# A change to a kernel

A Trainium2 kernel in raw Bass. Each change is traced through the code before it is run; then its result is given, and at the end why.

## The inputs

From the reference program:

~~~python
kernel_name = 'mk_sandwich_d1_jaxref_r8_a56e11'
_drawn_inputs = setup_inputs
def setup_inputs(seed: int=0):
    np.random.seed(seed)
    _w = jnp.asarray
    def _L0_attn_setup():
        import jax, jax.numpy as jnp
        import numpy as np
        DIM = 128
        BATCH = 4
        SEQ = 512
        key = jax.random.key(seed)
        ks = jax.random.split(key, 5)
        s = 1.0 / np.sqrt(DIM)
        x = jax.random.normal(ks[0], (BATCH, SEQ, DIM), dtype=jnp.float32)
        W_in = jax.random.uniform(ks[1], (DIM, DIM), jnp.float32, -s, s)
        b_in = jax.random.uniform(ks[2], (DIM,), jnp.float32, -s, s)
        W_out = jax.random.uniform(ks[3], (DIM, DIM), jnp.float32, -s, s)
        b_out = jax.random.uniform(ks[4], (DIM,), jnp.float32, -s, s)
        decay = jnp.float32(0.25)
        mix = jnp.float32(0.5)
        return {'x': x, 'W_in': W_in, 'b_in': b_in, 'W_out': W_out, 'b_out': b_out, 'decay': decay, 'mix': mix}
    _L0_attn_in = _L0_attn_setup()
    def _L0_ffn_setup():
        import jax, jax.numpy as jnp
        import numpy as np
        E = 8
        TOPK = 2
        D = 128
        F = 512
        B, S = (2, 64)
        def _gmm(x, W, expert_onehot):
            return jnp.einsum('te,td,edf->tf', expert_onehot, x, W)
        key = jax.random.key(seed)
        k1, k2, k3, k4, k5 = jax.random.split(key, 5)
        scale_d = 1.0 / np.sqrt(D)
        scale_f = 1.0 / np.sqrt(F)
        return {'inputs': jax.random.normal(k1, (B, S, D), jnp.float32), 'gate_kernel': jax.random.normal(k2, (D, E), jnp.float32) * scale_d, 'w0': jax.random.normal(k3, (E, D, F), jnp.float32) * scale_d, 'w1': jax.random.normal(k4, (E, D, F), jnp.float32) * scale_d, 'wo': jax.random.normal(k5, (E, F, D), jnp.float32) * scale_f}
    _L0_ffn_in = _L0_ffn_setup()
    _d = {'L0_attn_x': _L0_attn_in['x'], 'L0_attn_W_in': _L0_attn_in['W_in'], 'L0_attn_b_in': _L0_attn_in['b_in'], 'L0_attn_W_out': _L0_attn_in['W_out'], 'L0_attn_b_out': _L0_attn_in['b_out'], 'L0_attn_decay': _L0_attn_in['decay'], 'L0_attn_mix': _L0_attn_in['mix'], 'L0_ffn_gate_kernel': _L0_ffn_in['gate_kernel'], 'L0_ffn_w0': _L0_ffn_in['w0'], 'L0_ffn_w1': _L0_ffn_in['w1'], 'L0_ffn_wo': _L0_ffn_in['wo']}
    _x0 = _d['L0_attn_x']
    _d['L0_attn_x'] = jax.random.normal(jax.random.fold_in(jax.random.key(seed), 1), (8, 512, 128), dtype=_x0.dtype)
    del _x0
    return _d
def setup_inputs(seed=0):
    import zlib
    import numpy as np
    out = dict(_drawn_inputs(seed))
    spreads = {}
    factors = {}
    for name, (base, spread) in spreads.items():
        noise = np.random.default_rng([zlib.crc32(name.encode()), seed]).standard_normal(out[name].shape)
        drawn = base * np.exp(spread * noise) if base else spread * noise
        out[name] = jnp.asarray(drawn.astype(out[name].dtype))
    for name, factor in factors.items():
        out[name] = (out[name] * factor).astype(out[name].dtype)
    return out
~~~

## The kernel

This version passes the check below. Parts that the changes do not touch are left out, as marked.

~~~python
from contextlib import ExitStack
import concourse.bass as bass
from concourse import mybir
F32 = mybir.dt.float32
F32R = mybir.dt.float32r
BF16 = mybir.dt.bfloat16
I32 = mybir.dt.int32
U32 = mybir.dt.uint32
ALU = mybir.AluOpType
ACT = mybir.ActivationFunctionType
AX = mybir.AxisListType
P = 128
B, S, D = 8, 512, 128
E, F, K = 8, 512, 2
T = B * S
G = S // P
FC = F // P
EPS = 1e-5
REGION = T + P
ROW = D + 2
TILES = T * K // P + E - 1
SPARE = TILES - T * K // P
NO_PAIR = 2 * K * T
WCOLS = E * F
W_CHUNKS = WCOLS // D
BIAS_ROWS = 96
STEP = 8
PHASES = B - 1
FULL_TILES = STEP * (PHASES - 1)
LAST_TILES = TILES - FULL_TILES
OLD_TILES = FULL_TILES + STEP + E - 1
ROUNDS = range(-4, PHASES - 1)
RING = 16
Y_SLOTS = 4
PAIRS = 4
ROOT1, ROOT2, ROOT3 = 5, 4, 3
W_SPLITS = 8
GROUPS = ((0, 1), (1, 3), (3, 5), (5, 7), (7, 8))
def sandwich_kernel(nc, x_in, w_in_in, b_in_in, w_out_in, b_out_in, decay_in, mix_in,
                    gate_in, w0_in, w1_in, wo_in, out):
    ctx = ExitStack()
    with ctx:
        def sb(name, shape, dt=F32):
            return ctx.enter_context(nc.sbuf_tensor("sb_" + name, shape, dt))
        def sem(name):
            return ctx.enter_context(nc.semaphore(name))
        def pair(name, shape, dt=F32):
            return [sb(f"{name}{n}", shape, dt) for n in range(2)]
        expert_rows = nc.dram_tensor("expert_rows", [E * REGION + SPARE * P, ROW], F32)
        pair_rows = nc.dram_tensor("pair_rows", [T * K, D], F32)
# ... lines 51 to 83 left out
        pad_row = sb("pad_row", [P, ROW])
        stats1, stats2, stats3 = (pair(f"stats{n}_", [P, G, 6]) for n in (1, 2, 3))
        mv1, mv2, mv3 = (pair(f"mv{n}_", [P, G, 2]) for n in (1, 2, 3))
        sd1, sd2, sd3 = (pair(f"sd{n}_", [P, G]) for n in (1, 2, 3))
        rs1, rs2, rs3 = (pair(f"rs{n}_", [P, G]) for n in (1, 2, 3))
        nm1, nm3 = (pair(f"nm{n}_", [P, G]) for n in (1, 3))
        nm2 = sb("nm2", [P, B * G])
        early = sb("early", [P, 6 * S])
# ... lines 92 to 123 left out
        skipped = sb("skipped", [P, LAST_TILES])
        tile_expert = sb("tile_expert", [P, TILES])
        tile_chunk_i = sb("tile_chunk_i", [P, TILES], I32)
        tile_row_i = sb("tile_row_i", [P, TILES], I32)
        pad_start_i = sb("pad_start_i", [P, E], I32)
        taken_rows = sb("taken_rows", [P, RING, ROW])
        y_rows = [sb(f"y_rows{n}", [P, D]) for n in range(Y_SLOTS)]
        not_first = sb("not_first", [P, PAIRS])
        y_pair = pair("y_pair", [P, PAIRS], I32)
        x_hi, x_lo = pair("x_hi", [P, P], F32R), pair("x_lo", [P, P], F32R)
        gatedT = pair("gatedT", [P, F])
        silu = [w_raw[:, n * F:(n + 1) * F] for n in (0, 1)]
        gated = [w_raw[:, n * F:(n + 1) * F] for n in (2, 3)]
        pair_cols = G * K * D
        pairs_in = [w_raw[:, 4 * F + n * pair_cols:4 * F + (n + 1) * pair_cols] for n in range(5)]
        pairs_in += [early[:, n * pair_cols:(n + 1) * pair_cols] for n in range(2)]
        pairs_in += [w_raw[:, 4 * F + 5 * pair_cols:4 * F + 6 * pair_cols]]
        def pairs_of(first, end):
            if first in (5, 6):
                return early[:, (first - 5) * pair_cols:(end - 5) * pair_cols]
            at = 4 * F + min(first, 5) * pair_cols
            return w_raw[:, at:at + (end - first) * pair_cols]
        def pair_tile(n, k):
            at = (n % G * K + k) * D
            return pairs_in[n // G][:, at:at + D]
        stats4 = sb("stats4", [P, B * G, 6])
        mv4 = sb("mv4", [P, B * G, 2])
        scaled_var, sd4, inv4, rs4, nm4 = (sb(n, [P, B * G]) for n in (
            "scaled_var", "sd4", "inv4", "rs4", "nm4"))
        bank = [ctx.enter_context(nc.psum_tensor(f"bank{n}", [P, 512], F32)) for n in range(8)]
        p_xeT, p_l1, p_l2, p_gatedT = bank[:4]
        p_y = bank[4:6]
        p_wT = bank[5]
        def p_first(b):
            return bank[4] if b in (1, 3) else bank[6]
        def p_second(b):
            return bank[5] if b == 1 else bank[7]
        def before_in(bank_of, b):
            return max([n for n in range(b) if bank_of(n) is bank_of(b)], default=-1)
        s_x = [sem(f"x_in{n}") for n in range(5)]
        s_small, s_bias_in = sem("small_in"), sem("bias_in")
        s_w_in = [sem("w0_in"), sem("w1_in"), sem("wo_in")]
        s_w_hi, s_w0_lo, s_w1_lo = sem("w_hi"), sem("w0_lo"), sem("w1_lo")
        s_pool_const, s_pool_step, s_const = sem("pool_const"), sem("pool_step"), sem("const")
        s_wT_ps, s_wT = sem("wT_ps"), sem("wT")
        s_apart = sem("waited_apart")
        names_a = ("stats1 mv1 sd1 rs1 xn1 xn1T_ps shifted mixed hidden_ps hidden states attn_ps "
                   "nm1 nm3 stats2 mv2 sd2 rs2 x1 nm2 stats3 mv3 sd3 rs3 xn2 "
                   "xn2T_ps xn2T gate_ps gap top8 choice choice_f onehot taken total "
                   "rank_ps rank place4 place count late1 late2 late3 late_rs1 late_rs2 late_rs3")
        a = {n: sem("a_" + n) for n in names_a.split()}
        s_sent = [sem("rows_sent_even"), sem("rows_sent_odd")]
        s_spare, s_pads = sem("spare_rows"), sem("pads")
        s_b, s_table = sem("table_step"), sem("table")
        names_c = "xeT_ps x_hi x_lo l1_ps l2_ps silu gated gatedT_ps gatedT y_ps y not_first y_pair"
        c = {n: sem("c_" + n) for n in names_c.split()}
        s_rows_in = [sem(f"tile_in{n}") for n in range(RING)]
        s_y_sent = [sem(f"y_sent{n}") for n in range(Y_SLOTS)]
        names_d = "out_end m stats mv scaled sd inv rs nm normed out x1"
        d = {n: sem("d_" + n) for n in names_d.split()}
        s_exp, s_weight = sem("exp"), sem("weight")
        s_pairs_in = [sem(f"pairs_in{n}") for n in range(len(GROUPS))]
        s_out = sem("out_written")
        def wait(eng, s, value):
            if value > 0:
                eng.wait_ge(s, value)
        def wait_apart(eng, s, value):
            eng.wait_ge(s, value).then_inc(s_apart, 1)
        def sent_by(b):
            return 16 * K * G * (b // 2 + 1)
        def tiles_of_phase(p):
            first = STEP * (p - 1)
            return range(first, first + STEP if p < PHASES else TILES)
        def w_split(n):
            size = 2 * W_CHUNKS // W_SPLITS
            return n * size, size
        def subtract_hi(eng, first, size):
            span = slice(first, first + size)
            return eng.tensor_tensor(w_parts[:, span, 1, :], w_raw_chunks[:, span],
                                     w_parts[:, span, 0, :].bitcast(F32), ALU.subtract)
        def x_tile(b, j):
            return x[:, b * G + j, :]
        def sums(n):
            return pair_tile(n, 0)
        def normed_of(first, end):
            return pairs_of(first, end).rearrange("p (n k d) -> p n k d", k=K, d=D)[:, :, 0, :]
        def slots():
            for t in range(STEP * ROUNDS[0], TILES + 5):
                yield t // STEP, t % STEP, t
        def is_tile(t):
            return 0 <= t < TILES
        def is_batch(b):
            return 0 <= b < B
        block = ctx.enter_context(nc.Block())
        @block.sync
        def _(sp):
            tokens = x_in.rearrange("b (j p) d -> p (b j) d", p=P)
            def load_x(n, first, end):
                sp.dma_start(x[:, first * G:end * G],
                             tokens[:, first * G:end * G]).then_inc(s_x[n], 16)
            def load_w(n, w):
                sp.dma_start(w_raw[:, n * WCOLS:(n + 1) * WCOLS].rearrange(
                    "p (e f) -> p e f", e=E), w.rearrange("e d f -> d e f")
                             ).then_inc(s_w_in[n], 16)
            load_x(0, 0, 1)
            sp.dma_start(gate[:], gate_in).then_inc(s_small, 16)
            sp.dma_start(b_rows[:], b_out_in.rearrange("(o n) -> o n", o=1).broadcast_to(
                [BIAS_ROWS, D])).then_inc(s_bias_in, 16)
            load_x(1, 1, 2)
            sp.wait_ge(s_small, 16 * 6)
            load_w(0, w0_in)
            load_x(2, 2, 3)
            load_x(3, 3, 4)
            load_w(1, w1_in)
            load_x(4, 4, B)
            sp.dma_start(w_raw[:, 2 * WCOLS:].rearrange("p (e c n) -> p e c n", e=E, c=FC),
                         wo_in.rearrange("e (c p) n -> p e c n", p=P)).then_inc(s_w_in[2], 16)
            def load_tile(t):
                first = sp.value_load(tile_row_i[0:1, t:t + 1], min_val=0,
                                      max_val=E * REGION + (SPARE - 1) * P)
                sp.dma_start(taken_rows[:, t % RING, :],
                             expert_rows[bass.ds(first, P), :]).then_inc(s_rows_in[t % RING], 16)
            for p in range(1, PHASES + 1):
                if p == PHASES:
                    sp.wait_ge(a["count"], B)
                    for e in range(E):
                        first = sp.value_load(pad_start_i[0:1, e:e + 1], min_val=e * REGION,
                                              max_val=e * REGION + T)
                        sp.dma_start(expert_rows[bass.ds(first, P), :],
                                     pad_row[:]).then_inc(s_pads, 16)
                sp.wait_ge(s_table, p)
                sp.wait_ge(s_sent[p % 2], sent_by(p))
                sp.wait_ge(s_sent[1 - p % 2], sent_by(p - 1))
                if p == PHASES:
                    sp.wait_ge(s_pads, 16 * E)
                    sp.wait_ge(s_spare, 16 * SPARE)
                for t in tiles_of_phase(p):
                    wait(sp, c["y_pair"], (t - RING) // PAIRS + 1)
                    load_tile(t)
            def wait_sent(tiles):
                for n in range(Y_SLOTS):
                    sp.wait_ge(s_y_sent[n], 16 * len(range(n, tiles, Y_SLOTS)))
            wait_sent(OLD_TILES)
            pairs = pair_rows[:].rearrange("(b p n) d -> p b (n d)", b=B, p=P)
            for g, (first, end) in enumerate(GROUPS):
                if end == B:
                    wait_sent(TILES)
                sp.dma_start(pairs_of(first, end).rearrange("p (b n) -> p b n", b=end - first),
                             pairs[:, first:end]).then_inc(s_pairs_in[g], 16)
            results = out.rearrange("b (j p) d -> p b j d", p=P)
            for g, (first, end) in enumerate(GROUPS):
                if g < len(GROUPS) - 1:
                    sp.wait_ge(d["out"], g + 1)
                else:
                    sp.wait_ge(d["out_end"], 1)
                sp.dma_start(results[:, first:end],
                             x[:, first * G:end * G].rearrange("p (b j) d -> p b j d", j=G)
                             ).then_inc(s_out, 16)
            sp.wait_ge(s_out, 16 * len(GROUPS))
        @block.gpsimd
        def _(pool):
            pool.memset(ident[:], 0.0)
            pool.memset(before_b[:], 1.0)
            pool.memset(ones_f[:], 1.0)
            pool.memset(ones_b[:], 1.0)
            pool.memset(pad_row[:], 0.0).then_inc(s_pool_step, 1)
            pool.wait_ge(s_pool_step, 1)
            pool.affine_select(out=ident[:], in_=ident[:], compare_op=ALU.not_equal, fill=1.0,
                               base=0, pattern=[[-1, P]], channel_multiplier=1)
            pool.affine_select(out=before_b[:], in_=before_b[:], compare_op=ALU.is_gt, fill=0.0,
                               base=0, pattern=[[1, P]], channel_multiplier=-1)
            pool.memset(pad_row[:, D:D + 1], float(NO_PAIR))
            pool.iota(expert_i[:], pattern=[[1, E]], base=0, channel_multiplier=0)
            pool.iota(token2_i[:].rearrange("p (b j) -> p b j", b=B),
                      pattern=[[K * S, B], [K, G]], base=0, channel_multiplier=K * G)
            pool.iota(tile_i[:], pattern=[[P, LAST_TILES]], base=0,
                      channel_multiplier=0).then_inc(s_pool_const, 1)
            pool.wait_ge(s_pool_const, 1)
            for n in range(SPARE):
                first = E * REGION + n * P
                pool.dma_start(expert_rows[first:first + P, :], pad_row[:]).then_inc(s_spare, 16)
            def late_power(k, late, b, mv, sd, rs):
                pool.wait_ge(a[f"mv{k}"], b + 1)
                pool.tensor_tensor(sd[:], mv[:, :, 1], eps[:].broadcast_to([P, G]),
                                   ALU.add).then_inc(a[f"late{k}"], 1)
                pool.wait_ge(a[f"late{k}"], late + 1)
                pool.tensor_tensor(rs[:], sd[:], minus_half[:].broadcast_to([P, G]),
                                   ALU.pow).then_inc(a[f"late_rs{k}"], 1)
            def send_row(b, n):
                if not is_batch(b):
                    return
                j, k = n // K, n % K
                if n == 0:
                    wait_apart(pool, a["place"], b + 1)
                pool.indirect_dma_start(
                    expert_rows[:, :],
                    bass.IndirectOffsetOnAxis(ap=place[b % 2][:, k, j:j + 1], axis=0),
                    row[b % 2][:, j, :], None).then_inc(s_sent[b % 2], 16)
            def send_y(t):
                if not is_tile(t):
                    return
                slot, group = t % Y_SLOTS, t // PAIRS
                wait_apart(pool, c["y_pair"], group + 1)
                wait_apart(pool, c["y"], t + 1)
                pool.indirect_dma_start(
                    pair_rows[:, :],
                    bass.IndirectOffsetOnAxis(
                        ap=y_pair[group % 2][:, t % PAIRS:t % PAIRS + 1], axis=0),
                    y_rows[slot][:], None, bounds_check=T * K - 1,
                    oob_is_err=False).then_inc(s_y_sent[slot], 16)
            def a_slot(k, s):
                b1, b2, sent = k + 4, k + 3, k + 2
                if k == -4 and s == 4:
                    for n in range(W_SPLITS // 2):
                        pool.wait_ge(s_w_hi, n + 1)
                        first, size = w_split(n)
                        subtract_hi(pool, first, size // 2)
                        subtract_hi(pool, first + size // 2, size // 2).then_inc(s_w0_lo, 1)
                if s == 0:
                    send_row(sent, 0)
                elif s == 1:
                    if is_batch(b2) and b2 >= ROOT3:
                        late_power(3, b2 - ROOT3, b2, mv3[b2 % 2], sd3[b2 % 2], rs3[b2 % 2])
                    send_row(sent, 1)
                elif s == 2:
                    send_row(sent, 2)
                    send_row(sent, 3)
                elif s == 3:
                    send_row(sent, 4)
                    b = b1 + 1
                    if is_batch(b) and b >= ROOT1:
                        late_power(1, b - ROOT1, b, mv1[b % 2], sd1[b % 2], rs1[b % 2])
                elif s == 4:
                    send_row(sent, 5)
                    send_row(sent, 6)
                elif s == 5:
                    send_row(sent, 7)
                elif s == 7:
                    if is_batch(b1) and b1 >= ROOT2:
                        late_power(2, b1 - ROOT2, b1, mv2[b1 % 2], sd2[b1 % 2], rs2[b1 % 2])
            def one_over_sd(g, first, end):
                pool.wait_ge(d["scaled"], g + 1)
                pool.tensor_tensor(
                    sd4[:, first * G:end * G], scaled_var[:, first * G:end * G],
                    eps[:].broadcast_to([P, (end - first) * G]), ALU.add).then_inc(d["sd"], 1)
                pool.wait_ge(d["sd"], g + 1)
                pool.tensor_tensor(
                    inv4[:, first * G:end * G], sd4[:, first * G:end * G],
                    minus_half[:].broadcast_to([P, (end - first) * G]),
                    ALU.pow).then_inc(d["inv"], 1)
            for k, s, t in slots():
                send_y(t - 4)
                a_slot(k, s)
                if t == OLD_TILES + 8:
                    one_over_sd(0, *GROUPS[0])
            for g, (first, end) in enumerate(GROUPS[:-1]):
                one_over_sd(g + 1, *GROUPS[g + 1])
                pool.wait_ge(d["normed"], g + 1)
                pool.tensor_tensor(x[:, first * G:end * G], x[:, first * G:end * G],
                                   normed_of(first, end), ALU.add).then_inc(d["out"], 1)
        @block.scalar
        def _(act):
            for to, of in ((decay, decay_in), (mix, mix_in)):
                act.dma_start(to[:], of.rearrange("(o n) -> o n", o=1).broadcast_to(
                    [P, 1])).then_inc(s_small, 16)
            act.dma_start(w_in[:], w_in_in).then_inc(s_small, 16)
            act.dma_start(w_out[:], w_out_in).then_inc(s_small, 16)
            act.dma_start(b_in[:], b_in_in.rearrange("(p o) -> p o", o=1)).then_inc(s_small, 16)
            act.wait_ge(s_const, 1)
            def root(k, b, mv, sd):
                act.wait_ge(a[f"mv{k}"], b + 1)
                act.activation(sd[b % 2][:], mv[b % 2][:, :, 1], ACT.Sqrt,
                               bias=eps[:]).then_inc(a[f"sd{k}"], 1)
            def normalise1(b, first, end):
                if first == 0:
                    act.wait_ge(a["nm1"], b + 1)
                for j in range(first, end):
                    last = act.activation(xn1[:, j, :], x_tile(b, j), ACT.Identity,
                                          scale=rs1[b % 2][:, j:j + 1],
                                          bias=nm1[b % 2][:, j:j + 1])
                if end == G:
                    last.then_inc(a["xn1"], 1)
            def shift(b):
                if b == 0:
                    act.wait_ge(s_const, 2)
                act.wait_ge(a["xn1T_ps"], b + 1)
                act.activation(shifted[:, 1:S], p_first(b)[:, 0:S - 1], ACT.Copy,
                               scale=one_minus_mix[:]).then_inc(a["shifted"], 1)
            def relu(b):
                act.wait_ge(a["hidden_ps"], b + 1)
                act.activation(hidden, p_first(b)[:], ACT.Relu,
                               bias=b_in[:]).then_inc(a["hidden"], 1)
            def normalise3(b, first, end):
                n = b % 2
                if first == 0:
                    if b >= 2:
                        act.wait_ge(s_sent[n], sent_by(b - 2))
                    act.activation(row[n][:, :, D], token2_f[:, b * G:(b + 1) * G], ACT.Copy)
                    act.wait_ge(a["nm3"], b + 1)
                for j in range(first, end):
                    last = act.activation(row[n][:, j, 0:D], x_tile(b, j), ACT.Identity,
                                          scale=rs3[n][:, j:j + 1], bias=nm3[n][:, j:j + 1])
                if end == G:
                    last.then_inc(a["xn2"], 1)
            def turned(b):
                act.wait_ge(a["xn2T_ps"], b + 1)
                act.activation(xn2T, p_second(b)[:], ACT.Copy).then_inc(a["xn2T"], 1)
            def round_w(n):
                first, size = w_split(n)
                if n % (W_SPLITS // 2) == 0:
                    act.wait_ge(s_w_in[n // (W_SPLITS // 2)], 16)
                act.activation(w_parts[:, first:first + size, 0, :],
                               w_raw_chunks[:, first:first + size],
                               ACT.Copy).then_inc(s_w_hi, 1)
            def a_slot(k, s, part):
                b1, b2 = k + 4, k + 3
                if part == 0:
                    if s == 2 and is_batch(b1):
                        shift(b1)
                    elif s == 4 and is_batch(b1):
                        relu(b1)
                    elif s == 5 and is_batch(b2):
                        turned(b2)
                    elif s == 6 and is_batch(b1 + 1):
                        normalise1(b1 + 1, 1, 2)
                elif part == 1:
                    if s == 3 and is_batch(b2):
                        normalise3(b2, 0, 1)
                    elif s == 4 and is_batch(b2) and b2 >= ROOT3:
                        normalise3(b2, 3, 4)
                    elif s == 6 and is_batch(b1 + 1):
                        normalise1(b1 + 1, 2, 3)
                else:
                    if s == 1 and 0 <= b2 < ROOT3:
                        root(3, b2, mv3, sd3)
                    elif s == 3 and is_batch(b2):
                        normalise3(b2, 1, G if b2 < ROOT3 else 3)
                    elif s == 4 and b1 + 1 < ROOT1:
                        root(1, b1 + 1, mv1, sd1)
                    elif s == 5 and is_batch(b1 + 1):
                        normalise1(b1 + 1, 0, 1)
                    elif s == 6 and is_batch(b1 + 1):
                        normalise1(b1 + 1, 3, 4)
                    elif s == 7 and 0 <= b1 < ROOT2:
                        root(2, b1, mv2, sd2)
                    if k == -4 and s == 4:
                        round_w(0)
                        round_w(1)
                    elif k == -4 and s == 5:
                        round_w(2)
                    elif k == -4 and s == 7:
                        round_w(3)
                    elif k == -3 and s == 5:
                        round_w(4)
                        round_w(5)
                    elif k == -3 and s == 7:
                        round_w(6)
                    elif k == -2 and s == 5:
                        round_w(7)
                    elif k == -1 and s == 7:
                        act.activation(unused[:], eps[:], ACT.Silu)
            def first_part(t):
                if is_tile(t):
                    act.wait_ge(c["xeT_ps"], t + 1)
                    act.activation(x_hi[t % 2][:], p_xeT[:, 0:P], ACT.Copy).then_inc(c["x_hi"], 1)
            def gate_curve(t):
                if is_tile(t):
                    act.wait_ge(c["l1_ps"], t + 1)
                    act.activation(silu[t % 2][:], p_l1[:], ACT.Silu).then_inc(c["silu"], 1)
            def gated_turned(t):
                if is_tile(t):
                    act.wait_ge(c["gatedT_ps"], t + 1)
                    act.activation(gatedT[t % 2][:], p_gatedT[:],
                                   ACT.Copy).then_inc(c["gatedT"], 1)
            def take_y(t):
                if is_tile(t):
                    act.wait_ge(c["y_ps"], t + 1)
                    wait(act, s_y_sent[t % Y_SLOTS], 16 * (t // Y_SLOTS))
                    act.activation(y_rows[t % Y_SLOTS][:], p_y[t % 2][:, 0:D],
                                   ACT.Copy).then_inc(c["y"], 1)
            def normalise4(g, first, end):
                act.wait_ge(d["nm"], g + 1)
                for n in range(first * G, end * G):
                    last = act.activation(sums(n), sums(n), ACT.Identity,
                                          scale=rs4[:, n:n + 1], bias=nm4[:, n:n + 1])
                last.then_inc(d["normed"], 1)
            root(1, 0, mv1, sd1)
            normalise1(0, 0, G)
            for k, s, t in slots():
                first_part(t)
                take_y(t - 4)
                if t == OLD_TILES - 4:
                    act.wait_ge(a["gap"], B)
                    act.activation(weight[:, 1, :], logit_gap[:], ACT.Tanh,
                                   scale=0.5).then_inc(s_exp, 1)
                elif t == TILES + 2:
                    normalise4(0, *GROUPS[0])
                a_slot(k, s, 0)
                gate_curve(t - 1)
                a_slot(k, s, 1)
                gated_turned(t - 2)
                a_slot(k, s, 2)
            for g, (first, end) in enumerate(GROUPS):
                if g:
                    normalise4(g, first, end)
        @block.vector
        def _(dve):
# ... lines 531 to 553 left out
            def split_bias():
# ... lines 555 to 570 left out
                last.then_inc(s_const, 1)
            def mean_var(k, b, mv, of):
                wait_apart(dve, a[f"stats{k}"], b + 1)
                for j in range(G):
                    last = dve.bn_aggr(mv[b % 2][:, j, :], of[b % 2][:, j, :])
                last.then_inc(a[f"mv{k}"], 1)
            def inverse(k, b, root_last, sd, rs):
                if b < root_last:
                    dve.wait_ge(a[f"sd{k}"], b + 1)
                    dve.reciprocal(rs[b % 2][:], sd[b % 2][:]).then_inc(a[f"rs{k}"], 1)
                    dve.wait_ge(a[f"rs{k}"], b + 1)
                else:
                    dve.wait_ge(a[f"late_rs{k}"], b - root_last + 1)
            def minus_mean_over_sd(nm, b, mv, rs):
                return dve.scalar_tensor_tensor(out=nm, in0=mv[b % 2][:, :, 0], scalar=-1.0,
                                                in1=rs[b % 2][:], op0=ALU.mult, op1=ALU.mult)
            def sums1(b):
                if b < len(s_x):
                    dve.wait_ge(s_x[b], 16)
                for j in range(G):
                    last = dve.bn_stats(stats1[b % 2][:, j, :], x_tile(b, j))
                last.then_inc(a["stats1"], 1)
            def offset1(b):
                inverse(1, b, ROOT1, sd1, rs1)
                minus_mean_over_sd(nm1[b % 2][:], b, mv1, rs1).then_inc(a["nm1"], 1)
            def mix_rows(b):
                dve.wait_ge(a["shifted"], b + 1)
                dve.scalar_tensor_tensor(out=mixed, in0=p_first(b)[:], scalar=mix[:],
                                         in1=shifted, op0=ALU.mult,
                                         op1=ALU.add).then_inc(a["mixed"], 1)
            def scan(b):
                if b == 0:
                    split_bias()
                dve.wait_ge(a["hidden"], b + 1)
                dve.tensor_tensor_scan(states, decay_row[:], hidden, 0.0, ALU.mult,
                                       ALU.add).then_inc(a["states"], 1)
            def sums2(b):
                wait_apart(dve, a["attn_ps"], b + 1)
                for j in range(G):
                    last = dve.bn_stats(stats2[b % 2][:, j, :],
                                        p_first(b)[:, j * D:(j + 1) * D])
                last.then_inc(a["stats2"], 1)
            def residual(b):
                inverse(2, b, ROOT2, sd2, rs2)
                for j in range(G):
                    last = dve.scalar_tensor_tensor(
                        out=x_tile(b, j), in0=p_first(b)[:, j * D:(j + 1) * D],
                        scalar=rs2[b % 2][:, j:j + 1], in1=x_tile(b, j), op0=ALU.mult,
                        op1=ALU.add)
                last.then_inc(a["x1"], 1)
                minus_mean_over_sd(nm2[:, b * G:(b + 1) * G], b, mv2, rs2).then_inc(a["nm2"], 1)
            def add_nm2(b):
                if b == 0:
                    dve.wait_ge(a["nm2"], B)
                    dve.wait_ge(a["xn2"], B)
                dve.tensor_tensor(x[:, b * G:(b + 1) * G], x[:, b * G:(b + 1) * G],
                                  nm2[:, b * G:(b + 1) * G, None].broadcast_to([P, G, D]),
                                  ALU.add).then_inc(d["x1"], 1)
            def sums3(b):
                wait_apart(dve, a["x1"], b + 1)
                for j in range(G):
                    last = dve.bn_stats(stats3[b % 2][:, j, :], x_tile(b, j))
                last.then_inc(a["stats3"], 1)
            def offset3(b):
                inverse(3, b, ROOT3, sd3, rs3)
                minus_mean_over_sd(nm3[b % 2][:], b, mv3, rs3).then_inc(a["nm3"], 1)
            def logits(b):
                return p_second(b)[:, 0:G * E].rearrange("p (j e) -> p j e", j=G)
# ... lines 639 to 671 left out
            def put(b):
# ... lines 673 to 684 left out
                dve.tensor_scalar(count_i[n][:], p_second(b)[:, G * E:(G + 1) * E],
                                  float(P - 1 if b == B - 1 else 0), None,
                                  ALU.add).then_inc(a["count"], 1)
                dve.wait_ge(a["rank"], b + 1)
# ... lines 689 to 697 left out
            def signal(ins):
                steps[0] += 1
                ins.then_inc(s_b, 1)
                return steps[0]
# ... lines 702 to 713 left out
            def expert_ends(p):
                dve.wait_ge(s_b, done["avail"])
                done["ends"] = signal(dve.tensor_tensor_scan(
                    ends[:, 1:], ones_f[:, 0:E], avail[:], 0.0, ALU.mult, ALU.add))
            def experts_past(p):
                n = len(tiles_of_phase(p))
                done["skip"] = signal(dve.scalar_tensor_tensor(
                    out=skip[:], in0=used[:, 1:], scalar=float(REGION), in1=full[:], op0=ALU.add,
                    op1=ALU.subtract))
                dve.wait_ge(s_b, done["ends"])
                done["past"] = signal(dve.tensor_tensor(
                    past[:, 0:n, 0:E], tile_f[:, 0:n, None].broadcast_to([P, n, E]),
                    ends[:, None, 1:].broadcast_to([P, n, E]), ALU.is_ge))
            def experts_of_tiles(p):
                n, tiles = len(tiles_of_phase(p)), tiles_of_phase(p)
                dve.wait_ge(s_b, done["past"])
                done["expert"] = signal(dve.tensor_reduce(
                    tile_expert[:, tiles.start:tiles.stop], past[:, 0:n, 0:E], axis=AX.X, op=ALU.add))
                done["past_skip"] = signal(dve.tensor_tensor(
                    past_skip[:, 0:n, 0:E], past[:, 0:n, 0:E],
                    skip[:, None, :].broadcast_to([P, n, E]), ALU.mult))
            def rows_skipped(p):
                n, tiles = len(tiles_of_phase(p)), tiles_of_phase(p)
                dve.wait_ge(s_b, done["past_skip"])
                done["skipped"] = signal(dve.tensor_reduce(skipped[:, 0:n], past_skip[:, 0:n, 0:E],
                                                           axis=AX.X, op=ALU.add))
                dve.tensor_scalar(tile_chunk_i[:, tiles.start:tiles.stop],
                                  tile_expert[:, tiles.start:tiles.stop], float(E - 1),
                                  float(FC), ALU.min, ALU.mult)
            def rows_of_tiles(p):
                n, tiles = len(tiles_of_phase(p)), tiles_of_phase(p)
                dve.wait_ge(s_b, done["skipped"])
                dve.scalar_tensor_tensor(
                    out=tile_row_i[:, tiles.start:tiles.stop], in0=tile_f[:, 0:n],
                    scalar=used[:, 0:1], in1=skipped[:, 0:n], op0=ALU.add,
                    op1=ALU.add).then_inc(s_table, 1)
# ... lines 750 to 782 left out
            def last_ends():
                dve.wait_ge(s_b, done["skip"])
                done["skip"] = signal(dve.tensor_scalar(
                    skip16[:, E - 1:E], skip16[:, E - 1:E], float(-E * REGION), None, ALU.add))
                done["ends"] = signal(dve.tensor_tensor_scan(
                    ends16[:], ones_f[:, 0:2 * E], avail16[:], 0.0, ALU.mult, ALU.add))
            def last_past():
                dve.wait_ge(s_b, done["ends"])
                done["past"] = signal(dve.tensor_tensor(
                    past[:], tile_f[:, :, None].broadcast_to([P, LAST_TILES, 2 * E]),
                    ends16[:, None, :].broadcast_to([P, LAST_TILES, 2 * E]), ALU.is_ge))
                dve.wait_ge(s_b, done["past"])
                done["class"] = signal(dve.tensor_reduce(
                    tile_expert[:, FULL_TILES:], past[:], axis=AX.X, op=ALU.add))
            def last_skipped():
                done["past_skip"] = signal(dve.tensor_tensor(
                    past_skip[:], past[:],
                    skip16[:, None, :].broadcast_to([P, LAST_TILES, 2 * E]), ALU.mult))
                dve.wait_ge(s_b, done["past_skip"])
                done["skipped"] = signal(dve.tensor_reduce(skipped[:], past_skip[:], axis=AX.X,
                                                           op=ALU.add))
# ... lines 804 to 817 left out
            def split_rest(first, end):
                for n in range(first, end):
                    start, size = w_split(W_SPLITS // 2 + n // 2)
                    if n % 2 == 0:
                        dve.wait_ge(s_w_hi, W_SPLITS // 2 + n // 2 + 1)
                    last = subtract_hi(dve, start + n % 2 * size // 2, size // 2)
                if end == W_SPLITS:
                    last.then_inc(s_w1_lo, 1)
            def a_slot(k, s, part):
# ... lines 827 to 901 left out
                elif s == 7 and part == 0:
                    if has1:
                        sums2(b1)
                else:
                    if has1:
                        mean_var(2, b1, mv2, stats2)
                    if has2:
                        put(b2)
            def rest_part(t):
                if is_tile(t):
                    dve.wait_ge(c["x_hi"], t + 1)
                    dve.tensor_tensor(x_lo[t % 2][:], p_xeT[:, 0:P], x_hi[t % 2][:].bitcast(F32),
                                      ALU.subtract).then_inc(c["x_lo"], 1)
            def times_gate_curve(t):
                if is_tile(t):
                    dve.wait_ge(c["silu"], t + 1)
                    dve.wait_ge(c["l2_ps"], t + 1)
                    dve.tensor_tensor(gated[t % 2][:], p_l2[:], silu[t % 2][:],
                                      ALU.mult).then_inc(c["gated"], 1)
# ... lines 921 to 934 left out
            def weights():
                dve.wait_ge(s_exp, 1)
                dve.tensor_scalar(weight[:, 0, :], weight[:, 1, :], -0.5, 0.5, ALU.mult,
                                  ALU.add).then_inc(s_weight, 1)
                dve.tensor_scalar(half1[:], weight[:, 1, :], 0.5, 0.5, ALU.mult,
                                  ALU.add).then_inc(s_weight, 1)
                dve.wait_ge(s_weight, 2)
                dve.reciprocal(denom[:], weight[:, 0, :]).then_inc(s_weight, 1)
                dve.tensor_tensor(weight0_square[:], weight[:, 0, :], weight[:, 0, :],
                                  ALU.mult).then_inc(s_weight, 1)
                dve.wait_ge(s_weight, 3)
                dve.tensor_tensor(weight[:, 1, :], half1[:], denom[:],
                                  ALU.mult).then_inc(s_weight, 1)
                dve.wait_ge(s_weight, 5)
            def sum_pairs(g, first, end):
                dve.wait_ge(s_pairs_in[g], 16)
                for n in range(first * G, end * G):
                    last = dve.scalar_tensor_tensor(
                        out=sums(n), in0=pair_tile(n, 1),
                        scalar=weight[:, 1, n:n + 1], in1=sums(n), op0=ALU.mult, op1=ALU.add)
                last.then_inc(d["m"], 1)
            def stats_of(g, first, end):
                dve.wait_ge(d["m"], g + 1)
                for n in range(first * G, end * G):
                    last = dve.bn_stats(stats4[:, n, :], sums(n))
                last.then_inc(d["stats"], 1)
            def aggregate(g, first, end):
                dve.wait_ge(d["stats"], g + 1)
                for n in range(first * G, end * G):
                    last = dve.bn_aggr(mv4[:, n, :], stats4[:, n, :])
                last.then_inc(d["mv"], 1)
            def scaled(g, first, end):
                dve.wait_ge(d["mv"], g + 1)
                dve.tensor_tensor(scaled_var[:, first * G:end * G], mv4[:, first * G:end * G, 1],
                                  weight0_square[:, first * G:end * G],
                                  ALU.mult).then_inc(d["scaled"], 1)
            def scale(g, first, end):
                dve.wait_ge(d["inv"], g + 1)
                dve.tensor_tensor(rs4[:, first * G:end * G], inv4[:, first * G:end * G],
                                  weight[:, 0, first * G:end * G], ALU.mult).then_inc(d["rs"], 1)
            def offset(g, first, end):
                dve.wait_ge(d["rs"], g + 1)
                dve.scalar_tensor_tensor(out=nm4[:, first * G:end * G],
                                         in0=mv4[:, first * G:end * G, 0], scalar=-1.0,
                                         in1=rs4[:, first * G:end * G], op0=ALU.mult,
                                         op1=ALU.mult).then_inc(d["nm"], 1)
            sums1(0)
            mean_var(1, 0, mv1, stats1)
            offset1(0)
            constants()
            for k, s, t in slots():
                rest_part(t)
                if k in ROUNDS:
                    a_slot(k, s, 0)
                times_gate_curve(t - 1)
                pairs_of_tiles(t)
                if k in ROUNDS:
                    a_slot(k, s, 1)
                if t == OLD_TILES - 2:
                    weights()
                elif t == OLD_TILES + 6:
                    sum_pairs(0, *GROUPS[0])
                elif t == OLD_TILES + 7:
                    stats_of(0, *GROUPS[0])
                    aggregate(0, *GROUPS[0])
                    scaled(0, *GROUPS[0])
                if t >= FULL_TILES + 4 and t % 2 == 0 and is_batch((t - FULL_TILES) // 2 - 2):
                    add_nm2((t - FULL_TILES) // 2 - 2)
            for g in range(1, len(GROUPS) + 1):
                now, before = (g, *GROUPS[g % len(GROUPS)]), (g - 1, *GROUPS[g - 1])
                if g < len(GROUPS):
                    sum_pairs(*now)
                if g < len(GROUPS):
                    stats_of(*now)
                if g:
                    scale(*before)
                if g < len(GROUPS):
                    aggregate(*now)
                if g:
                    offset(*before)
                if g < len(GROUPS):
                    scaled(*now)
            first, end = GROUPS[-1]
            dve.wait_ge(d["normed"], len(GROUPS))
            dve.tensor_tensor(x[:, first * G:end * G], x[:, first * G:end * G],
                              normed_of(first, end), ALU.add).then_inc(d["out_end"], 1)
        @block.tensor
        def _(pe):
            pe.wait_ge(s_pool_const, 1)
            pe.wait_ge(s_small, 16 * 6)
            pe.transpose(p_wT[:, 0:D], w_in[:], ident[:])
            pe.transpose(p_wT[:, D:2 * D], w_out[:], ident[:]).then_inc(s_wT_ps, 1)
            def turn1(b):
                pe.wait_ge(a["xn1"], b + 1)
                wait(pe, a["x1"], before_in(p_first, b) + 1)
                for j in range(G):
                    last = pe.transpose(p_first(b)[:, j * P:(j + 1) * P], xn1[:, j, :], ident[:])
                last.then_inc(a["xn1T_ps"], 1)
            def times_w_in(b):
                if b == 0:
                    pe.wait_ge(s_wT, 1)
                pe.wait_ge(a["mixed"], b + 1)
                pe.matmul(p_first(b)[:], w_inT[:], mixed, start=True,
                          stop=True).then_inc(a["hidden_ps"], 1)
            def times_w_out(b):
                if b == 0:
                    pe.wait_ge(s_const, 8)
                pe.wait_ge(a["states"], b + 1)
                pe.matmul(p_first(b)[:], ones_b[0:BIAS_ROWS, :],
                          b_parts[:, None, :].broadcast_to([BIAS_ROWS, G, D]), start=True,
                          stop=False)
                for j in range(G):
                    last = pe.matmul(p_first(b)[:, j * D:(j + 1) * D],
                                     states[:, j * P:(j + 1) * P], w_outT[:], start=False,
                                     stop=(j == G - 1))
                last.then_inc(a["attn_ps"], 1)
            def turn2(b):
                pe.wait_ge(a["xn2"], b + 1)
                wait(pe, a["count"], before_in(p_second, b) + 1)
                for j in range(G):
                    last = pe.transpose(p_second(b)[:, j * P:(j + 1) * P], row[b % 2][:, j, 0:D],
                                        ident[:])
                last.then_inc(a["xn2T_ps"], 1)
            def times_gate(b):
                pe.wait_ge(a["xn2T"], b + 1)
                for j in range(G):
                    last = pe.matmul(p_second(b)[:, j * E:(j + 1) * E],
                                     xn2T[:, j * P:(j + 1) * P], gate[:], start=True, stop=True)
                last.then_inc(a["gate_ps"], 1)
            def ranks(b):
                n, p_rank = b % 2, p_second(b)
                pe.wait_ge(a["total"], b + 1)
                pe.matmul(p_rank[:, G * E:(G + 1) * E], ones_b[:], taken[1 - n][:, G, :],
                          start=True, stop=True)
                pe.matmul(p_rank[:, 0:G * E], before_b[:],
                          taken[n][:, 0:G, :].rearrange("p j e -> p (j e)"), start=True,
                          stop=False)
                for j in range(G - 1):
                    pe.matmul(p_rank[:, (j + 1) * E:G * E], ones_b[:],
                              taken[n][:, j:j + 1, :].broadcast_to([P, G - 1 - j, E]),
# ... lines 1075 to 1078 left out
            def a_slot(k, s, part):
                b1, b2 = k + 4, k + 3
                if part == 0:
                    if s == 5 and is_batch(b1) and k >= 0:
                        times_w_out(b1)
                    elif s == 7 and is_batch(b2):
                        ranks(b2)
                else:
                    if s == 1 and is_batch(b1):
                        turn1(b1)
                    elif s == 3 and is_batch(b1):
                        times_w_in(b1)
                    elif s == 4 and is_batch(b2):
                        turn2(b2)
                    elif s == 5 and is_batch(b2):
                        times_gate(b2)
                    if s == 5 and is_batch(b1) and k < 0:
                        times_w_out(b1)
            def turn_tile(t):
                if is_tile(t):
                    pe.wait_ge(s_rows_in[t % RING], 16 * (t // RING + 1))
                    pe.transpose(p_xeT[:, 0:P], taken_rows[:, t % RING, 0:D],
                                 ident[:]).then_inc(c["xeT_ps"], 1)
            def layer(to, x_hi, x_lo, first_chunk):
                w_hi, w_lo = (w_parts[:, bass.ds(first_chunk, FC), part, :] for part in (0, 1))
                pe.matmul(to, x_hi, w_hi, start=True, stop=False)
                pe.matmul(to, x_lo, w_hi, start=False, stop=False)
                return pe.matmul(to, x_hi, w_lo, start=False, stop=True)
            chunks = {}
            def chunk_of(t):
                if is_tile(t):
                    if t == 0 or t % STEP == 0 and t <= FULL_TILES:
                        pe.wait_ge(s_table, t // STEP + 1)
                    chunks[t] = pe.value_load(tile_chunk_i[0:1, t:t + 1], min_val=0,
                                              max_val=(E - 1) * FC)
# ... lines 1114 to 1135 left out
            def last_layer(t):
                if not is_tile(t):
                    return
                if t == 0:
                    pe.wait_ge(s_w_in[2], 16)
                    pe.wait_ge(a["x1"], 4)
                elif t == 1:
                    pe.wait_ge(a["count"], 2)
# ... lines 1144 to 1161 left out
_INS = ["L0_attn_x", "L0_attn_W_in", "L0_attn_b_in", "L0_attn_W_out", "L0_attn_b_out",
        "L0_attn_decay", "L0_attn_mix", "L0_ffn_gate_kernel", "L0_ffn_w0", "L0_ffn_w1",
        "L0_ffn_wo"]
def kernel(**inputs):
# ... lines 1166 to 1171 left out
    for name in _INS:
        array = np.ascontiguousarray(inputs[name]).reshape(np.shape(inputs[name]) or (1,))
        arrays["in_" + name] = array
        args.append(nc.dram_tensor("in_" + name, array.shape, _mybir.dt.from_np(array.dtype),
                                   kind="ExternalInput").ap())
    out = nc.dram_tensor("out_dram", (B, S, D), F32, kind="ExternalOutput").ap()
    sandwich_kernel(nc, *args, out)
    r = run_bass_kernel_spmd(nc, [arrays], core_ids=[0])
    return r.results[0]["out_dram"]
~~~

## The check

Each version is built for the chip and then run in the instruction-level simulator with its race detector on. The run must end, and the outputs must be finite and agree with the reference within bounds. A version can fail by a data race, a semaphore race, a deadlock, NaN or inf, wrong values, a read of memory that it has not written, or a refusal by the build. The simulator fills memory that was never written with NaN and refuses most reads of bytes that still belong to an earlier tile.

## Change 1, to the kernel above

~~~diff
--- before.py
+++ after.py
@@ -179,11 +179,11 @@
         c = {n: sem("c_" + n) for n in names_c.split()}
         s_rows_in = [sem(f"tile_in{n}") for n in range(RING)]
         s_y_sent = [sem(f"y_sent{n}") for n in range(Y_SLOTS)]
-        names_d = "out_end m stats mv scaled sd inv rs nm normed out x1"
+        names_d = "out_end m stats mv scaled sd inv rs nm normed x1"
         d = {n: sem("d_" + n) for n in names_d.split()}
         s_exp, s_weight = sem("exp"), sem("weight")
         s_pairs_in = [sem(f"pairs_in{n}") for n in range(len(GROUPS))]
-        s_out = sem("out_written")
+        s_base, s_out = sem("x_written"), sem("out_written")
         def wait(eng, s, value):
             if value > 0:
                 eng.wait_ge(s, value)
@@ -263,6 +263,11 @@
             def wait_sent(tiles):
                 for n in range(Y_SLOTS):
                     sp.wait_ge(s_y_sent[n], 16 * len(range(n, tiles, Y_SLOTS)))
+            results = out.rearrange("b (j p) d -> p (b j) d", p=P)
+            for first, end in GROUPS[:-1]:
+                sp.wait_ge(d["x1"], end)
+                sp.dma_start(results[:, first * G:end * G],
+                             x[:, first * G:end * G]).then_inc(s_base, 16)
             wait_sent(OLD_TILES)
             pairs = pair_rows[:].rearrange("(b p n) d -> p b (n d)", b=B, p=P)
             for g, (first, end) in enumerate(GROUPS):
@@ -270,15 +275,10 @@
                     wait_sent(TILES)
                 sp.dma_start(pairs_of(first, end).rearrange("p (b n) -> p b n", b=end - first),
                              pairs[:, first:end]).then_inc(s_pairs_in[g], 16)
-            results = out.rearrange("b (j p) d -> p b j d", p=P)
-            for g, (first, end) in enumerate(GROUPS):
-                if g < len(GROUPS) - 1:
-                    sp.wait_ge(d["out"], g + 1)
-                else:
-                    sp.wait_ge(d["out_end"], 1)
-                sp.dma_start(results[:, first:end],
-                             x[:, first * G:end * G].rearrange("p (b j) d -> p b j d", j=G)
-                             ).then_inc(s_out, 16)
+            first, end = GROUPS[-1]
+            sp.wait_ge(d["out_end"], 1)
+            sp.dma_start(results[:, first * G:end * G],
+                         x[:, first * G:end * G]).then_inc(s_out, 16)
             sp.wait_ge(s_out, 16 * len(GROUPS))
         @block.gpsimd
         def _(pool):
@@ -374,13 +374,20 @@
             for k, s, t in slots():
                 send_y(t - 4)
                 a_slot(k, s)
-                if t == OLD_TILES + 8:
+                if t == OLD_TILES + 7:
                     one_over_sd(0, *GROUPS[0])
-            for g, (first, end) in enumerate(GROUPS[:-1]):
-                one_over_sd(g + 1, *GROUPS[g + 1])
+                elif t == OLD_TILES + 9:
+                    one_over_sd(1, *GROUPS[1])
+            def add_normed(g, first, end):
+                pool.wait_ge(s_base, 16 * len(GROUPS[:-1]))
                 pool.wait_ge(d["normed"], g + 1)
-                pool.tensor_tensor(x[:, first * G:end * G], x[:, first * G:end * G],
-                                   normed_of(first, end), ALU.add).then_inc(d["out"], 1)
+                pool.dma_start(out.rearrange("b (j p) d -> p (b j) d", p=P)[
+                    :, first * G:end * G], normed_of(first, end),
+                               accum_op=ALU.add).then_inc(s_out, 16)
+            for g in range(2, len(GROUPS)):
+                one_over_sd(g, *GROUPS[g])
+                add_normed(g - 2, *GROUPS[g - 2])
+            add_normed(len(GROUPS) - 2, *GROUPS[-2])
         @block.scalar
         def _(act):
             for to, of in ((decay, decay_in), (mix, mix_in)):
@@ -992,28 +999,32 @@
                     a_slot(k, s, 1)
                 if t == OLD_TILES - 2:
                     weights()
+                elif t == OLD_TILES + 5:
+                    sum_pairs(0, *GROUPS[0])
                 elif t == OLD_TILES + 6:
-                    sum_pairs(0, *GROUPS[0])
-                elif t == OLD_TILES + 7:
                     stats_of(0, *GROUPS[0])
                     aggregate(0, *GROUPS[0])
                     scaled(0, *GROUPS[0])
+                elif t == OLD_TILES + 7:
+                    sum_pairs(1, *GROUPS[1])
+                elif t == OLD_TILES + 8:
+                    stats_of(1, *GROUPS[1])
+                    scale(0, *GROUPS[0])
+                    aggregate(1, *GROUPS[1])
+                    offset(0, *GROUPS[0])
+                    scaled(1, *GROUPS[1])
                 if t >= FULL_TILES + 4 and t % 2 == 0 and is_batch((t - FULL_TILES) // 2 - 2):
                     add_nm2((t - FULL_TILES) // 2 - 2)
-            for g in range(1, len(GROUPS) + 1):
-                now, before = (g, *GROUPS[g % len(GROUPS)]), (g - 1, *GROUPS[g - 1])
-                if g < len(GROUPS):
-                    sum_pairs(*now)
-                if g < len(GROUPS):
-                    stats_of(*now)
-                if g:
-                    scale(*before)
-                if g < len(GROUPS):
-                    aggregate(*now)
-                if g:
-                    offset(*before)
-                if g < len(GROUPS):
-                    scaled(*now)
+            for g in range(2, len(GROUPS)):
+                now, before = (g, *GROUPS[g]), (g - 1, *GROUPS[g - 1])
+                sum_pairs(*now)
+                stats_of(*now)
+                scale(*before)
+                aggregate(*now)
+                offset(*before)
+                scaled(*now)
+            scale(len(GROUPS) - 1, *GROUPS[-1])
+            offset(len(GROUPS) - 1, *GROUPS[-1])
             first, end = GROUPS[-1]
             dve.wait_ge(d["normed"], len(GROUPS))
             dve.tensor_tensor(x[:, first * G:end * G], x[:, first * G:end * G],
~~~

### Trace

1. The hunks in order, without judgement.
 - Names: `d["out"]` goes. `s_base` (name "x_written") comes beside `s_out`.
 - SP: before `wait_sent(OLD_TILES)`, four DMAs copy `x` batches 0 to 6 to `out` after `d["x1"]` waits, adding to `s_base`. After the pair loads only group 4 is stored, after `d["out_end"]`.
 - Pool: `one_over_sd(0)` moves from `OLD_TILES + 8` to `+ 7`, and `one_over_sd(1)` lands at `+ 9`. The SBUF adds into `x` become `dma_start(..., accum_op=ALU.add)` into `out`, adding to `s_out`.
 - DVE: `sum_pairs(0)` moves to `+ 5`, statistics of group 0 to `+ 6`, `sum_pairs(1)` to `+ 7`, and the rest of group 1 with `scale(0)` and `offset(0)` to `+ 8`. The tail loop starts at 2 and its last trip is unrolled.

2. Constants. T = 4096, so TILES = 64 + 7 = 71; FULL_TILES = 48, OLD_TILES = 63. `slots()` runs t from -32 to 75. The named slots are 68, 69, 70 and 71 on DVE, and 70 and 72 on Pool; all exist. TILES + 2 = 73 remains ACT's `normalise4(0)`.

3. Are the base stores ordered after the last write of `x`? `add_nm2(b)` runs at t = 52, 54, ..., 66 for b = 0 to 7, each incrementing `d["x1"]`. SP waits for 1, 3, 5 and 7, so batches 0; 1-2; 3-4; 5-6 have landed before their DMA issues. `add_nm2(0)` itself waits for `a["nm2"]` and `a["xn2"]` at 8, so the printed producers have finished. Later writers of `x[:, 0:28]`: the only one was Pool's `tensor_tensor`, which is removed. The final DVE add touches columns 28 to 31 alone. No write can meet the base reads.

4. Can SP now hold up something DVE needs? SP reaches the base stores after `load_tile(70)`. The last wait, for x1 = 7, is met at DVE slot 64. DVE first needs SP's pair loads at slot 68, in `sum_pairs(0)`. The pair load needs `wait_sent(63)`, meaning tiles 0 to 62 sent; Pool sends tile 62 at slot 66, after ACT's `take_y(62)` in slot 66, and DVE's share, `times_gate_curve(62)`, is in slot 63. So the wait at slot 68 rests only on earlier DVE work.

5. The cross-engine waits of the moved work, by hand.
 - DVE 69: stats, aggregate, scaled for group 0 make `d["scaled"]` = 1.
 - Pool 70: `send_y(66)`, then `one_over_sd(0)` waits for 1. Tile 66's `gated` comes from DVE slot 67, so `send_y(66)` does not need DVE 70 by any printed line. It yields `d["inv"]` = 1.
 - DVE 70: `sum_pairs(1)` waits for `s_pairs_in[1]`, issued after the same `wait_sent(63)`.
 - DVE 71: `times_gate_curve(70)` needs ACT's `gate_curve(70)`, slot 71. ACT first does `take_y(67)`, needing tile 63 sent (Pool slot 67). Then `scale(0)` waits for inv = 1, from Pool 70; `offset(0)` gives `d["nm"]` = 1; `scaled(1)` gives 2.
 - Pool 72: `send_y(68)`, then scaled >= 2, from DVE 71.
 - ACT 73: `normalise4(0)` waits for nm = 1, given at DVE 71, before its `take_y(70)` of slot 74.
 `pairs_of_tiles`, `use_tiles` and `last_layer` are left out or partly so. The printed waits form no circle.

6. The tail. DVE g = 2: `sum_pairs(2)`, stats, `scale(1)` (inv 2 from Pool 72), `offset(1)` gives nm 2, scaled 3. Pool g = 2: `one_over_sd(2)` gives inv 3; `add_normed(0)` waits for normed 1, ACT 73. DVE g = 3: `scale(2)` uses inv 3, scaled 4. Pool g = 3: inv 4, then `add_normed(1)` waits normed 2, resting on nm 2. DVE g = 4: `sum_pairs(4)` needs `wait_sent(71)`; Pool sent tile 70 at slot 74, before its tail. Then `scale(3)`, `offset(3)`, scaled 5. Pool g = 4: inv 5, `add_normed(2)`. After the loops DVE runs `scale(4)` and `offset(4)` while Pool waits for normed 4, met through nm 4. ACT's fifth normalise follows nm 5. Each of the five groups gets scale, offset and inverse once and in order, so every `g + 1` count holds.

7. Does the accumulating DMA race with the base store? The Trainium skill's DMA page warns that an accumulate reads its destination and writes later, with nothing holding the bytes, so the earlier DMA's semaphore must be awaited. Pool has `pool.wait_ge(s_base, 16 * len(GROUPS[:-1]))`, 64. Exactly four DMAs give 16 each, so 64 means all four are complete; no partial count is consulted. The accumulates cover batches 0, 1-2, 3-4 and 5-6, disjoint from one another and from SP's batch 7. Each names a destination element once.

8. Legality and shape. That page allows accumulation only from GpSimd's queue, which `pool.dma_start` is; both sides are fp32, so there is no cast. Source: `normed_of(1, 3)` has 2·8·128 = 2048 columns, giving [128, 8, 128] with step 256. Destination `"b (j p) d -> p (b j) d"`: b step 65536 = 4 · 16384, so (b j) merges, the form `tokens` already uses for `x_in`; the slice is [128, 8, 128]. Group 0 gives [128, 4, 128] on both sides. Group 3 reads `early` columns 0 to 2047 of 3072. The last dim is contiguous, 512-byte runs.

9. Source bytes: `sums(n)` is half k = 0 of each pair; ACT writes it in place and `d["normed"] >= g + 1` covers it. `silu` and `gated` stay in w_raw columns 0 to 2047, while pairs begin at 2048. No printed line writes those bytes afterwards.

10. Is `s_out` ambiguous with two issuing queues? Increments: Pool 4 × 16, SP 1 × 16, total 80. The sole wait is 80, needing every one of them. Removing `d["out"]` removes both its printed increment and its printed wait. The semaphore count is unchanged.

11. Values. Before: `x + normed` on Pool. Now `out` receives `x` and then adds `normed` in fp32: the same sum. Group 4 still waits for `d["normed"]` 5, adds on DVE and signals `out_end`. `weights()` at slot 61 precedes `sum_pairs(0)` at 68.

12. Weighing: no circular wait, unordered pair or miscounted semaphore appears. The riskiest access is the accumulating DMA onto the just-stored `out`; the `s_base` wait for 64 closes it. What remains is the builder's handling of `accum_op` to DRAM and the unprinted slots. The forecast is a pass.

Verdict before the run: it passes the check (chance of passing: 82 in 100).

### Result

The version failed with a semaphore race.

~~~text
SemaphoreRace: SP (I-1270) increments semaphore 223:out_written from 64 to 80 and is not ordered after Pool (I-10930)'s wait for it >= 64, which can be met by Pool (I-1925) (incremented it to 16), Pool (I-1932) (incremented it to 32), Pool (I-1939) (incremented it to 48), Pool (I-1942) (incremented it to 64) and also by Pool (I-1932) (incremented it to 32), Pool (I-1939) (incremented it to 48), Pool (I-1942) (incremented it to 64) and this update: on hardware the wait may pass after either.
~~~

## Trying a fix

Pool's wait I-10930 wants `out_written` >= 64; its four counted increments, 16 to 64, are Pool's own. SP's I-1270 adds the fifth 16. No printed Pool line waits on `s_out`, so the wait is likely a closing one the build adds for Pool's DMAs; step 10 missed it. SP's store follows `d["out_end"]`, hence `normed` 5, but none of Pool's four completions. SP's 16 with only three of Pool's also makes 64, so Pool may pass with an accumulate in flight. The fault was set off by giving Pool's `accum_op` DMAs and SP's group 4 store one `s_out`. A repair must separate the two counts. SP waiting for 64 first would also order them, but would tie that independent store to Pool's DMAs. No other printed Pool DMA semaphore is shared with SP.

~~~diff
--- before.py
+++ after.py
@@ -185,4 +185,5 @@
         s_pairs_in = [sem(f"pairs_in{n}") for n in range(len(GROUPS))]
         s_base, s_out = sem("x_written"), sem("out_written")
+        s_last = sem("last_written")
         def wait(eng, s, value):
             if value > 0:
@@ -279,6 +280,7 @@
             sp.wait_ge(d["out_end"], 1)
             sp.dma_start(results[:, first * G:end * G],
-                         x[:, first * G:end * G]).then_inc(s_out, 16)
-            sp.wait_ge(s_out, 16 * len(GROUPS))
+                         x[:, first * G:end * G]).then_inc(s_last, 16)
+            sp.wait_ge(s_last, 16)
+            sp.wait_ge(s_out, 16 * len(GROUPS[:-1]))
         @block.gpsimd
         def _(pool):
~~~

Only Pool's four DMAs now raise `s_out`, so 64 means all four for both Pool's wait and SP's. SP's last store alone makes `s_last` 16, and SP waits for both before it ends. The patch adds one semaphore; `out_written` is number 223 and the core has 256, so space is likely. The first message came near the end of the run, but the accumulated values were not yet compared, which leaves some risk. Chance of passing: 88 in 100.

The patched version passed the check.

The run confirms that separate counts remove the race and that the outputs agree with the reference; the patched version was not run on a chip. The origin of Pool's wait remains an inference that the run did not test. The patch cures the fault: no wait on either semaphore can be met by the other queue's increment. It costs one semaphore, keeps every part of the change, and puts no wait between Pool's accumulates and SP's last store. Ordering SP's last increment after Pool's four would satisfy the rule behind this message as well.

## Why change 1 failed

The rule that decides the case: an increment which a wait for at least a count did not count is safe when it is ordered after that wait, or after the increments that the wait counted. It races when it is ordered after neither and can stand in for one that the wait counted, as SP's last increment could.

Before the change, `s_out` was raised by SP alone, and the semaphores of Pool's DMAs, `s_spare`, `s_sent` and `s_y_sent`, by Pool alone. The Trainium skill's DMA page gives a like warning for DMAs in flight that share a semaphore.

On a chip (not run) the output of the failing version appears safe either way: SP's wait for 80 needs all five increments, and no printed Pool work follows. Only Pool's own wait could pass early.

The trace in hindsight. Step 10 went wrong. It asked the right question, whether `s_out` is ambiguous with two issuing queues, then closed it with "The sole wait is 80, needing every one of them." That counted only printed waits and assumed that the built program holds no other.

The printed code held the warning: `then_inc(s_out, 16)` on both `pool.dma_start` and `sp.dma_start`, with no order between SP's increment and Pool's. The count to make was whether a set that holds SP's increment and lacks one of Pool's reaches Pool's own total, 64 of 80.

Step 12's "no circular wait, unordered pair or miscounted semaphore appears" repeats the error. Step 7 holds: `s_base` has four increments, all from SP, and 64 needs every one. The patched version leaves that wait as it was.

To carry over. When a change lets two queues raise one semaphore, check against this race, for each wait on it, that every increment which the wait does not count is ordered after the wait, or after the increments that it counts. A final wait for the full sum does not clear a wait for one queue's share, which the built program may hold unprinted.
